# A change to a kernel

A Trainium2 kernel in Tile for eight cores. Each change is traced through the code before it is run; then its result is given, and at the end why.

## The inputs

From the reference program:

~~~python
kernel_name = 'mk_macaron_d1_jaxref_r8_1ba0fc'
_drawn_inputs = setup_float32
def setup_float32(seed: int=0):
    np.random.seed(seed)
    _w = jnp.asarray
    def _L0_attn_setup():
        import jax, jax.numpy as jnp
        import numpy as np
        DIM = 128
        HEADS = 16
        DIM_HEAD = 64
        INNER = HEADS * DIM_HEAD
        EPS = 1e-10
        def safe_softmax(s):
            m = jnp.max(s, axis=-1, keepdims=True)
            e = jnp.exp(s - m)
            return e / (jnp.sum(e, axis=-1, keepdims=True) + EPS)
        key = jax.random.key(0)
        ks = jax.random.split(key, 6)
        B, N = (4, 256)
        x = jax.random.normal(ks[0], (B, N, DIM), dtype=jnp.float32)
        s_in = 1.0 / np.sqrt(DIM)
        s_inner = 1.0 / np.sqrt(INNER)
        Wq = jax.random.uniform(ks[1], (INNER, DIM), jnp.float32, -s_in, s_in)
        Wk = jax.random.uniform(ks[2], (INNER, DIM), jnp.float32, -s_in, s_in)
        Wv = jax.random.uniform(ks[3], (INNER, DIM), jnp.float32, -s_in, s_in)
        Wo = jax.random.uniform(ks[4], (DIM, INNER), jnp.float32, -s_inner, s_inner)
        bo = jax.random.uniform(ks[5], (DIM,), jnp.float32, -s_inner, s_inner)
        return {'x': x, 'Wq': Wq, 'Wk': Wk, 'Wv': Wv, 'Wo': Wo, 'bo': bo}
    _L0_attn_in = _L0_attn_setup()
    def _L0_ffn_setup():
        import jax, jax.numpy as jnp
        import numpy as np
        TOP_K = 8
        key = jax.random.key(0)
        k0, k1, k2, k3, k4 = jax.random.split(key, 5)
        B, S, D, E, F = (4, 256, 128, 64, 96)
        scale = 0.02
        return {'hidden_states': jax.random.normal(k0, (B, S, D), dtype=jnp.float32), 'gate_w': jax.random.normal(k1, (E, D), dtype=jnp.float32) * scale, 'gate_proj': jax.random.normal(k2, (E, D, F), dtype=jnp.float32) * scale, 'up_proj': jax.random.normal(k3, (E, D, F), dtype=jnp.float32) * scale, 'down_proj': jax.random.normal(k4, (E, F, D), dtype=jnp.float32) * scale}
    _L0_ffn_in = _L0_ffn_setup()
    _d = {'L0_attn_x': _L0_attn_in['x'], 'L0_attn_Wq': _L0_attn_in['Wq'], 'L0_attn_Wk': _L0_attn_in['Wk'], 'L0_attn_Wv': _L0_attn_in['Wv'], 'L0_attn_Wo': _L0_attn_in['Wo'], 'L0_attn_bo': _L0_attn_in['bo'], 'L0_ffn_gate_w': _L0_ffn_in['gate_w'], 'L0_ffn_gate_proj': _L0_ffn_in['gate_proj'], 'L0_ffn_up_proj': _L0_ffn_in['up_proj'], 'L0_ffn_down_proj': _L0_ffn_in['down_proj']}
    _x0 = _d['L0_attn_x']
    _d['L0_attn_x'] = jax.random.normal(jax.random.fold_in(jax.random.key(0), 1), (16, 256, 128), dtype=_x0.dtype)
    del _x0
    return _d
def setup_float32(seed=0):
    import zlib
    import numpy as np
    out = dict(_drawn_inputs(seed))
    spreads = {}
    factors = {'L0_attn_Wq': 4.633,
     'L0_attn_Wk': 4.598,
     'L0_attn_bo': 2.804,
     'L0_ffn_gate_w': 8.0,
     'L0_ffn_gate_proj': 8.0,
     'L0_ffn_up_proj': 8.0,
     'L0_ffn_down_proj': 8.0}
    for name, (base, spread) in spreads.items():
        noise = np.random.default_rng([zlib.crc32(name.encode()), seed]).standard_normal(out[name].shape)
        drawn = base * np.exp(spread * noise) if base else spread * noise
        out[name] = jnp.asarray(drawn.astype(out[name].dtype))
    for name, factor in factors.items():
        out[name] = (out[name] * factor).astype(out[name].dtype)
    return out
def setup_inputs():
    return {k: jnp.asarray(v).astype(jnp.bfloat16) for k, v in setup_float32(0).items()}
~~~

## The kernel

This version passes the check below.

~~~python
from itertools import islice, zip_longest
from concourse import mybir
import concourse.bass as bass
from concourse.masks import make_identity
ACT = mybir.ActivationFunctionType
ALU = mybir.AluOpType
AX = mybir.AxisListType
ET = mybir.EngineType
BF = mybir.dt.bfloat16
F32 = mybir.dt.float32
PSUM = bass.MemoryType.PSUM
NCORES = 8
E, F, D = 64, 96, 128
NJ, NC3 = 16, 3
LN_EPS = 1e-5
SM_EPS = 1e-10
def input_shard_spec():
    return {"L0_attn_x": (("core_a", "core_b", "hbm"), None, None)}
def kernel(tc, ins, outs):
    nc = tc.nc
    out = outs[0][:, :, :]
    ins = {k: v[tuple(slice(None) for _ in v.shape)] for k, v in ins.items()}
    x_in = ins["L0_attn_x"]
    wg_in = ins["L0_ffn_gate_proj"]
    wu_in = ins["L0_ffn_up_proj"]
    wd_in = ins["L0_ffn_down_proj"]
    with (
        tc.sbuf_pool(name="const", bufs=1) as cp,
        tc.sbuf_pool(name="work", bufs=2) as wp,
        tc.tile_pool(name="psA", bufs=6, space=PSUM) as psA,
        tc.tile_pool(name="psY", bufs=2, space=PSUM) as psY,
        tc.manual_schedule(engines={ET.SP, ET.Activation}),
    ):
        def spdma(out, in_):
            return nc.sync.dma_start(out=out, in_=in_)
        xb = cp.tile([128, 2, 2, D], BF, name="xb")
        for b in range(2):
            spdma(xb[:, b], x_in[b].rearrange("(p c) d -> p c d", c=2))
        gwn = cp.tile([E, D], BF, name="gwn")
        spdma(gwn[:], ins["L0_ffn_gate_w"][:, :])
        wg = cp.tile([128, E * F], BF, name="wg")
        wu = cp.tile([128, E * F], BF, name="wu")
        wd = cp.tile([128, NJ, NC3 * D], BF, name="wd")
        wd_v = wd_in.rearrange("e f d -> (e f d)").rearrange("(j p q) -> p j q", p=128, q=NC3 * D)
        def load_gu(e0, e1):
            for w, src in ((wg, wg_in), (wu, wu_in)):
                spdma(w[:, e0 * F:e1 * F].rearrange("p (e f) -> p e f", f=F),
                      src[e0:e1].rearrange("e d f -> d e f"))
        def load_d(j0, j1):
            spdma(wd[:, j0:j1], wd_v[:, j0:j1])
        load_gu(0, 4)
        load_gu(4, 12)
        load_gu(12, 24)
        load_gu(24, 32)
        load_d(0, 3)
        load_gu(32, 40)
        warm = cp.tile([128, 1], F32, name="warm")
        nc.vector.memset(warm[:], 0.0)
        nc.scalar.activation(warm[:], warm[:], ACT.Silu)
        id32 = cp.tile([128, 128], F32, name="id32")
        make_identity(nc, id32[:])
        idb = cp.tile([128, 128], BF, name="idb")
        nc.scalar.copy(idb[:], id32[:])
        onec = cp.tile([128, 1], BF, name="onec")
        nc.vector.memset(onec[:], 1.0)
        mhalf = cp.tile([128, 1], F32, name="mhalf")
        nc.vector.memset(mhalf[:], -0.5)
        ones1 = cp.tile([1, 128], BF, name="ones1")
        nc.vector.memset(ones1[:], 1.0)
        vt = [cp.tile([128, 2, 16, 65], BF, name=f"v{b}") for b in range(2)]
        for b in range(2):
            nc.gpsimd.memset(vt[b][:, :, :, 64:65], 1.0)
        gwT = cp.tile([128, E], F32, name="gwT")
        zz = cp.tile([128, 512], BF, name="zz")
        nc.vector.memset(zz[:], 0.0)
        for _ in range(11):
            pz = psA.tile([128, 512], F32, name="pz", tag="a")
            nc.tensor.matmul(pz[:], lhsT=zz[:, 0:128], rhs=zz[:], start=True, stop=True)
        pace = [1]
        def W(k):
            for _ in range(k * pace[0]):
                yield
        NS = 4
        sel = cp.tile([E, 4 * NS, 32], BF, name="sel")
        nc.gpsimd.tensor_copy(sel[:], idb[:E, 0:4 * NS].unsqueeze(2).to_broadcast([E, 4 * NS, 32]))
        def flat(ap):
            return ap.rearrange("p a t -> p (a t)")
        def layernorm(x, xh, C, lw=2):
            st = wp.tile([128, C, 6], F32, name=f"st{C}")
            mv = wp.tile([128, C, 2], F32, name=f"mv{C}")
            for c in range(C):
                nc.vector.bn_stats(st[:, c], x[:, c])
            for c in range(C):
                nc.vector.bn_aggr(mv[:, c], st[:, c])
            rs = wp.tile([128, C], F32, name=f"rs{C}")
            nc.vector.tensor_scalar(rs[:], mv[:, :, 1], LN_EPS, None, ALU.add)
            for k in range(0, C, 2):
                nc.gpsimd.tensor_tensor(out=rs[:, k:k + 2], in0=rs[:, k:k + 2], in1=mhalf[:].to_broadcast([128, 2]),
                                        op=ALU.pow)
            yield from W(lw)
            for c in range(C):
                nc.vector.tensor_scalar(xh[:, c], x[:, c], mv[:, c, 0:1], rs[:, c:c + 1], ALU.subtract, ALU.mult)
        def route_x(x, xT, C, box, lw=2, lx=1):
            xh = wp.tile([128, C, D], F32, name=f"xh{C}")
            yield from layernorm(x, xh, C, lw)
            yield from W(lx)
            xT32 = wp.tile([128, C, 128], F32, name=f"xT32{C}")
            for k in range(0, C, 2):
                pt = psA.tile([128, 2, 128], F32, name="pt", tag="a")
                for c in range(2):
                    nc.tensor.transpose(pt[:, c], xh[:, k + c], id32[:])
                nc.scalar.copy(xT[:, 128 * k:128 * k + 256], flat(pt[:]))
                nc.vector.tensor_copy(xT32[:, k:k + 2], pt[:])
            box.append(xT32)
        def route_w(xT32, C, tagn, post, exp=False, lag=2):
            pl = psA.tile([128, C, E], F32, name="pl", tag="a")
            for c in range(C):
                nc.tensor.matmul(pl[:, c], lhsT=xT32[:, c], rhs=gwT[:], start=True, stop=True)
            lg = wp.tile([128, C, E], F32, name=f"lg{C}")
            nc.vector.tensor_copy(lg[:], pl[:])
            m8 = wp.tile([128, C, 8], F32, name=f"m8{C}")
            lr = wp.tile([128, C, E], F32, name=f"lr{C}")
            nm = wp.tile([128, C], F32, name=f"nm{C}")
            th = wp.tile([128, C, E], F32, name=f"th{C}")
            ee = wp.tile([128, C, E], F32, name=f"ee{C}")
            for c in range(C):
                nc.vector.max(m8[:, c], lg[:, c])
            nc.vector.tensor_scalar(nm[:], m8[:, :, 0], -1.0 if exp else -0.5, None, ALU.mult)
            yield from W(1)
            for c in range(C):
                nc.scalar.activation(th[:, c], lg[:, c], ACT.Exp if exp else ACT.Tanh, bias=nm[:, c:c + 1],
                                     scale=1.0 if exp else 0.5)
                nc.vector.match_replace(lr[:, c], m8[:, c], lg[:, c], -3.0e38)
            nc.vector.tensor_tensor(out=lr[:], in0=lr[:], in1=lg[:], op=ALU.not_equal)
            yield from W(1)
            if exp:
                nc.vector.tensor_tensor(out=ee[:], in0=th[:], in1=lr[:], op=ALU.mult)
            else:
                nc.vector.tensor_scalar(lg[:], th[:], -1.0, 1.0, ALU.mult, ALU.add)
                nc.vector.scalar_tensor_tensor(ee[:], th[:], 1.0, lr[:], ALU.add, ALU.mult)
                for k in range(0, C, 2):
                    nc.vector.reciprocal(lg[:, k:k + 2], lg[:, k:k + 2])
                yield from W(1)
                nc.vector.tensor_tensor(out=ee[:], in0=ee[:], in1=lg[:], op=ALU.mult)
            sm = wp.tile([128, C], F32, name=f"sm{C}")
            nc.vector.tensor_reduce(out=sm[:], in_=ee[:], axis=AX.X, op=ALU.add)
            nc.vector.reciprocal(sm[:], sm[:])
            cw = wp.tile([128, C, E], BF, name=f"cw{C}")
            for c in range(C):
                nc.vector.tensor_scalar(cw[:, c], ee[:, c], sm[:, c:c + 1], 0.5, ALU.mult, ALU.mult)
            yield from W(lag)
            pc = psA.tile([E, C, 128], BF, name="pc", tag="a")
            for c in range(C):
                nc.tensor.transpose(pc[:, c], cw[:, c], idb[:])
            cwT = wp.tile([E, C * 128], BF, name=f"cwT{C}")
            nc.vector.tensor_copy(cwT[:], flat(pc[:]))
            dr = nc.dram_tensor(f"cw_{tagn}", [E, C * 128], BF)
            spdma(dr[:, :], cwT[:])
            post(dr, cwT)
        def spread(dr, wb, j0=0):
            for i in range(4):
                spdma(wb[32 * i:32 * i + 32, j0:], dr[4 * j0 + i::4, :].unsqueeze(0).to_broadcast([32, NJ - j0, 256]))
        def spread_pe(cwT, wb):
            for j in range(0, NS, 2):
                p = psA.tile([128, 2, 256], F32, name="pw2", tag="a")
                for k in range(2):
                    nc.tensor.matmul(p[:, k], lhsT=flat(sel[:, 4 * (j + k):4 * (j + k) + 4]), rhs=cwT[:],
                                     start=True, stop=True)
                nc.vector.tensor_copy(wb[:, j:j + 2], p[:])
        wgv = wg[:].rearrange("p (j i c) -> p j c i", c=NC3, i=128)
        wuv = wu[:].rearrange("p (j i c) -> p j c i", c=NC3, i=128)
        class Ffn:
            def __init__(self, units, xT, wb, y, done, pool_of, sfx="", su_bufs=10, h_bufs=14, early=False):
                self.units, self.xT, self.wb, self.y, self.done = units, xT, wb, y, done
                self.pool_of, self.sfx, self.su_bufs, self.h_bufs, self.early = pool_of, sfx, su_bufs, h_bufs, early
                self.su, self.h = {}, {}
            def gu(self, n, m):
                j, b = self.units[n]
                if m == 0 and n not in self.su:
                    self.su[n] = wp.tile([128, 6, 256], BF, name="su" + self.sfx, bufs=self.su_bufs)
                g = psA.tile([128, 512], F32, name="g", tag="a")
                u = psA.tile([128, 512], F32, name="u", tag="a")
                for w, p in ((wgv, g), (wuv, u)):
                    if b is None:
                        nc.tensor.matmul(p[:], lhsT=w[:, j, m], rhs=self.xT[:], start=True, stop=True)
                    else:
                        for k in range(2):
                            q = 2 * m + k
                            nc.tensor.matmul(p[:, 256 * k:256 * k + 256], lhsT=w[:, 2 * j + q // 3, q % 3],
                                             rhs=self.xT[:, 256 * b:256 * b + 256], start=True, stop=True)
                s = wp.tile([128, 512], BF, name="s", bufs=4)
                nc.scalar.activation(s[:], g[:], ACT.Silu)
                so = flat(self.su[n][:, 2 * m:2 * m + 2])
                if (m == 2 and not (self.early and n < 8 and n % 2)) or (self.early and 3 * n + m < 7):
                    ub = wp.tile([128, 512], BF, name="ub", bufs=3)
                    nc.scalar.copy(ub[:], u[:])
                    (nc.gpsimd if self.early and n < 5 else nc.vector).tensor_mul(so, s[:], ub[:])
                else:
                    nc.vector.tensor_mul(so, s[:], u[:])
            def jb(self, v, i):
                j, b = self.units[v]
                return (j, i) if b is None else (2 * j + i, b)
            def hm(self, v, i):
                jj, bb = self.jb(v, i)
                assert bb + (0 if self.early else 2) in ready
                sv = self.su[v][:, i::2] if self.units[v][1] is None else self.su[v][:, 3 * i:3 * i + 3]
                if (v, i) not in self.h:
                    self.h[v, i] = wp.tile([128, 3, 256], BF, name="h" + self.sfx, bufs=self.h_bufs)
                (nc.gpsimd if self.pool_of(v, i) else nc.vector).tensor_mul(
                    self.h[v, i][:], sv, self.wb[:, bb, jj].unsqueeze(1).to_broadcast([128, 3, 256]))
            def down(self, v, i, c3, t):
                jj, bb = self.jb(v, i)
                if bb not in self.y:
                    self.y[bb] = psY.tile([128, 2, D], F32, name="y", tag="y")
                nc.tensor.matmul(
                    self.y[bb][:, t], lhsT=self.h[v, i][:, c3, 128 * t:128 * t + 128],
                    rhs=wd[:, jj, c3 * D:c3 * D + D],
                    start=(jj == 0 and c3 == 0 and t == 0),
                    stop=(jj == NJ - 1 and c3 == NC3 - 1), skip_group_check=True)
                if jj == NJ - 1 and c3 == NC3 - 1 and t == 1:
                    self.done(bb)
                if c3 == NC3 - 1 and t == 1:
                    del self.h[v, i]
            def run(self, hsched, dlag=0.0, dmin={}):
                N = len(self.units)
                dsched, pool_t = {}, 0.0
                for n in sorted(hsched):
                    for v in hsched[n]:
                        pool_t = max(pool_t, n + 0.3 + (dlag if n < 11 else 0.0))
                        pool_t += 0.7 * (self.pool_of(v, 0) + self.pool_of(v, 1))
                        dsched.setdefault(max(int(pool_t) + 1, dmin.get(v, 0)), []).append(v)
                for n in range(max(max(dsched), N - 1) + 1):
                    downs = [(v, i, c3, t) for v in dsched.get(n, []) for i in range(2)
                             for c3 in range(NC3) for t in range(2)]
                    for m in range(3):
                        if n < N:
                            self.gu(n, m)
                        if m == 0:
                            for v in hsched.get(n, []):
                                self.hm(v, 0)
                                self.hm(v, 1)
                                self.su[v] = None
                        for d in downs[(len(downs) * m) // 3:(len(downs) * (m + 1)) // 3]:
                            self.down(*d)
                        yield
        wnat, wT = {}, {}
        def load_attn_weights():
            for n in ("q", "k", "v"):
                wnat[n] = cp.tile([128, 8, D], BF, name=f"wn{n}")
                spdma(wnat[n][:], ins[f"L0_attn_W{n}"].rearrange("(a p) d -> p a d", p=128))
            wnat["o"] = cp.tile([128, 8, D], BF, name="wno")
            spdma(wnat["o"][:], ins["L0_attn_Wo"].rearrange("p (a d) -> p a d", d=D))
            bo2 = cp.tile([1, 2, D], BF, name="bo2")
            for c in range(2):
                spdma(bo2[:, c], ins["L0_attn_bo"].unsqueeze(0))
            return bo2
        def prep_attn_weights():
            for n in ("q", "k", "v", "o"):
                wT[n] = cp.tile([128, 8, D], BF, name=f"wT{n}")
                for hf in range(2):
                    p = psA.tile([128, 4, D], BF, name="pw", tag="a")
                    for a in range(4):
                        nc.tensor.transpose(p[:, a], wnat[n][:, 4 * hf + a], idb[:])
                    if n == "q":
                        nc.scalar.mul(wT[n][:, 4 * hf:4 * hf + 4], p[:], 0.125)
                    else:
                        nc.scalar.copy(wT[n][:, 4 * hf:4 * hf + 4], p[:])
                    yield
        rl = cp.tile([128, 2, 8, 2, 2], F32, name="rl")
        class Attn:
            def __init__(self, b):
                self.b = b
                self.qk, self.pe, self.o, self.oT = {}, {}, {}, {}
            def pre(self, x):
                b = self.b
                xh = wp.tile([128, 2, D], BF, name="xhb")
                yield from layernorm(x, xh, 2)
                yield from W(1)
                pt = psA.tile([128, 2, 128], BF, name="pta", tag="a")
                for c in range(2):
                    nc.tensor.transpose(pt[:, c], xh[:, c], idb[:])
                self.xT = wp.tile([128, 256], BF, name="xTa")
                nc.vector.tensor_copy(self.xT[:], flat(pt[:]))
                yield from W(1)
                for hp in range(2):
                    self.proj(hp)
                    yield
                for c in range(2):
                    for hf in range(2):
                        self.vproj(c, hf)
                        yield
                self.bias()
                for hp in range(2, 8):
                    self.proj(hp)
                    yield
            def vproj(self, c, hf):
                pv = psA.tile([128, 8, 64], F32, name="pv", tag="a")
                nc.tensor.matmul(flat(pv[:]), lhsT=self.xT[:, 128 * c:128 * c + 128],
                                 rhs=flat(wT["v"][:, 4 * hf:4 * hf + 4]), start=True, stop=True)
                nc.scalar.copy(vt[self.b][:, c, 8 * hf:8 * hf + 8, 0:64], pv[:])
            def bias(self):
                self.po = psY.tile([128, 2, D], F32, name="po", tag="y")
                nc.tensor.matmul(flat(self.po[:]), lhsT=ones1[:], rhs=flat(bo2[:]),
                                 start=True, stop=False, skip_group_check=True)
            def proj(self, hp):
                pqk = psA.tile([128, 2, 256], F32, name="pqk", tag="a")
                nc.tensor.matmul(pqk[:, 0], lhsT=wT["q"][:, hp], rhs=self.xT[:], start=True, stop=True)
                nc.tensor.matmul(pqk[:, 1], lhsT=wT["k"][:, hp], rhs=self.xT[:], start=True, stop=True)
                qk = wp.tile([128, 2, 256], BF, name="qk", bufs=16)
                nc.vector.tensor_copy(qk[:], pqk[:])
                self.qk[hp] = qk
            def scores(self, hp):
                qk = self.qk.pop(hp)
                ss = [psA.tile([128, 2, 256], F32, name=f"s{h}", tag="a") for h in "ab"]
                for kc in range(2):
                    for hh, s in enumerate(ss):
                        r = slice(64 * hh, 64 * hh + 64)
                        nc.tensor.matmul(s[:, kc], lhsT=qk[r, 1, 128 * kc:128 * kc + 128], rhs=qk[r, 0],
                                         start=True, stop=True)
                pe = wp.tile([128, 2, 2, 256], BF, name="pe", bufs=4)
                for hh, s in enumerate(ss):
                    nc.scalar.activation(pe[:, hh], s[:], ACT.Exp)
                self.pe[hp] = pe
            def scores_safe(self, hp):
                qk = self.qk.pop(hp)
                pe = wp.tile([128, 2, 2, 256], BF, name="pe", bufs=4)
                for hh in range(2):
                    r = slice(64 * hh, 64 * hh + 64)
                    s = psA.tile([128, 2, 256], F32, name="sq", tag="a")
                    for qc in range(2):
                        nc.tensor.matmul(s[:, qc], lhsT=qk[r, 0, 128 * qc:128 * qc + 128], rhs=qk[r, 1],
                                         start=True, stop=True)
                    nmx = wp.tile([128, 2], F32, name="nmx")
                    nc.vector.tensor_reduce(out=nmx[:], in_=s[:], axis=AX.X, op=ALU.max)
                    nc.vector.tensor_scalar(nmx[:], nmx[:], -1.0, None, ALU.mult)
                    p = wp.tile([128, 2, 256], BF, name="pq")
                    for qc in range(2):
                        nc.scalar.activation(p[:, qc], s[:, qc], ACT.Exp, bias=nmx[:, qc:qc + 1])
                    pT = psA.tile([128, 2, 256], BF, name="pT", tag="a")
                    for kc in range(2):
                        for qc in range(2):
                            nc.tensor.transpose(pT[:, kc, 128 * qc:128 * qc + 128], p[:, qc, 128 * kc:128 * kc + 128],
                                                idb[:])
                    nc.vector.tensor_copy(pe[:, hh], pT[:])
                self.pe[hp] = pe
            def av(self, hp):
                pe = self.pe.pop(hp)
                pav = psA.tile([128, 2, 2, 65], F32, name="pav", tag="a")
                for hh in range(2):
                    for qc in range(2):
                        for kc in range(2):
                            nc.tensor.matmul(pav[:, qc, hh], lhsT=pe[:, hh, kc, 128 * qc:128 * qc + 128],
                                             rhs=vt[self.b][:, kc, 2 * hp + hh], start=(kc == 0), stop=(kc == 1))
                r = rl[:, self.b, hp].unsqueeze(3)
                nc.vector.tensor_scalar(r, pav[:, :, :, 64:65], SM_EPS, None, ALU.add)
                nc.vector.reciprocal(r, r)
                o = wp.tile([128, 2, 2, 64], BF, name="o", bufs=4)
                nc.vector.tensor_mul(o[:], pav[:, :, :, 0:64], r.to_broadcast([128, 2, 2, 64]))
                self.o[hp] = o
            def outt(self, hp):
                o = self.o.pop(hp)
                pot = psA.tile([128, 2, 128], BF, name="pot", tag="a")
                for qc in range(2):
                    nc.tensor.transpose(pot[:, qc], o[:, qc].rearrange("p h d -> p (h d)"), idb[:])
                oT = wp.tile([128, 2, 128], BF, name="oT", bufs=4)
                nc.scalar.copy(oT[:], pot[:])
                self.oT[hp] = oT
            def outp(self, hp):
                oT = self.oT.pop(hp)
                for qc in range(2):
                    nc.tensor.matmul(self.po[:, qc], lhsT=oT[:, qc], rhs=wT["o"][:, hp],
                                     start=False, stop=(hp == 7), skip_group_check=True)
        x1 = cp.tile([128, 2, 2, D], F32, name="x1")
        x2 = cp.tile([128, 2, 2, D], F32, name="x2")
        x3 = [cp.tile([128, 2, D], BF, name=f"x3{b}") for b in range(2)]
        every = [cp.tile([128, 8, 2 * D], BF, name=f"every{b}") for b in range(4)]
        xTs = [cp.tile([128, 512], BF, name=f"xT{i}") for i in range(2)]
        wbs = [cp.tile([128, 2, NJ, 256], BF, name="wb")] * 2
        jobs = []
        ready = set()
        def drive(main, starts={}, speed=1):
            for k, _ in enumerate(main):
                for f in starts.get(k, []):
                    jobs.append(f())
                for _ in range(speed):
                    for g in list(jobs):
                        if next(g, jobs) is jobs:
                            jobs.remove(g)
        rt = [[], []]
        xr = [route_x(xb[:, b], xTs[0][:, 256 * b:256 * b + 256], 2, rt[b]) for b in range(2)]
        for _ in zip_longest(*xr):
            pass
        pg = psA.tile([128, E], BF, name="pg", tag="a")
        nc.tensor.transpose(pg[:], gwn[:], idb[:E, :E])
        nc.vector.tensor_copy(gwT[:], pg[:])
        drs = []
        def start(b):
            cwTs = []
            yield from route_w(rt[b][0], 2, f"a{b}", lambda dr, c: (drs.append(dr), cwTs.append(c)), lag=3)
            if len(drs) == 2:
                load_gu(40, 48)
                for k in range(2):
                    spread(drs[k], wbs[0][:, k], NS)
                load_d(3, 7)
                load_gu(48, 64)
                load_d(7, 16)
            yield
            spread_pe(cwTs[0], wbs[0][:, b])
            ready.add(b)
        bo2 = None
        def aloads():
            nonlocal bo2
            bo2 = load_attn_weights()
            yield
        att = [Attn(b) for b in range(2)]
        def done1(b):
            nc.vector.tensor_add(x1[:, b], y1[b][:], xb[:, b])
            jobs.append(att[b].pre(x1[:, b]))
        y1 = {}
        units1 = [(j, None) for j in range(4)] + [(j, b) for b in range(2) for j in range(2, 8)]
        hs1 = {5: [0], 6: [1], 7: [2], 8: [3], 9: [4], 10: [5, 6], 11: [7, 8], 12: [9], 13: [10], 14: [11], 15: [12, 13],
               16: [14, 15]}
        ffn1 = Ffn(units1, xTs[0], wbs[0], y1, done1,
                   lambda v, i: (i == 0 or v in (2, 10)) and v not in (9, 14, 15), h_bufs=14, early=True).run(hs1, 0.7)
        drive(islice(ffn1, 48), {0: [lambda: start(0), lambda: start(1)], 18: [aloads],
                                 33: [prep_attn_weights]})
        jobs.append(ffn1)
        nc.scalar.activation(warm[:], warm[:], ACT.Exp)
        def route2(b, tag="b"):
            nc.vector.tensor_add(x2[:, b], att[b].po[:], x1[:, b])
            bx = []
            yield from route_x(x2[:, b], xTs[1][:, 256 * b:256 * b + 256], 2, bx, 2 + b, 1 + b)
            yield from W(1 + 2 * b)
            yield from route_w(bx[0], 2, f"{tag}{b}", lambda dr, _: spread(dr, wbs[1][:, b]), exp=(b == 0), lag=2 + 3 * b)
            ready.add(b + 2)
        seq = [(b, hp) for b in range(2) for hp in range(8)]
        def astep(i):
            if i < len(seq):
                att[seq[i][0]].scores(seq[i][1])
            if 1 <= i <= len(seq):
                att[seq[i - 1][0]].av(seq[i - 1][1])
            if 3 <= i < len(seq) + 3:
                att[seq[i - 3][0]].outt(seq[i - 3][1])
            if i >= 4:
                att[seq[i - 4][0]].outp(seq[i - 4][1])
                if seq[i - 4][1] == 7:
                    jobs.append(route2(seq[i - 4][0]))
        def amain():
            for i in range(len(seq)):
                while seq[i][1] not in att[seq[i][0]].qk:
                    yield
                astep(i)
                yield
        def atail():
            for i in range(len(seq), len(seq) + 4):
                astep(i)
                yield
        pace[0] = 2
        drive(amain(), speed=3)
        pace[0] = 1
        ov = out.rearrange("(r b) (p c) d -> b p r c d", b=2, c=2)
        ov = out.rearrange("(r b) (p c) d -> b p r c d", b=2, c=2)
        def send(b, k):
            cc.remote_dma_broadcast_einops(every[k][:], flat(x3[b][:]), remote_sem=cc.sems[k], repeat="R p f -> S p R f")
            cc.wait_inc(cc.sems[k], 16, acquire=[every[k][:]])
            spdma(ov[b], every[k][:].rearrange("p r (c d) -> p r c d", c=2))
        def done2(b):
            nc.vector.tensor_add(x3[b][:], y2[b][:], x2[:, b])
            send(b, b)
        okn = cp.tile([1, 1], mybir.dt.int32, name="okn")
        oks = cp.tile([128, 8], BF, name="oks")
        oka = cp.tile([128, 8, 8], BF, name="oka")
        def check():
            mx = wp.tile([128, 2], F32, name="mx")
            rf = rl[:].rearrange("p b h q k -> p (b h q k)")
            nc.vector.tensor_reduce(out=mx[:, 0:1], in_=rf, axis=AX.X, op=ALU.max)
            nc.vector.tensor_reduce(out=mx[:, 1:2], in_=rf, axis=AX.X, op=ALU.min)
            yield from W(1)
            nc.vector.tensor_scalar(mx[:, 0:1], mx[:, 0:1], 1.0e2, None, ALU.is_le)
            nc.vector.scalar_tensor_tensor(oks[:], mx[:, 1:2].to_broadcast([128, 8]), 1.0e-30,
                                           mx[:, 0:1].to_broadcast([128, 8]), ALU.is_ge, ALU.mult)
            cc.remote_dma_broadcast_einops(oka[:], oks[:], remote_sem=cc.sems[4], repeat="R p f -> S p R f")
            cc.wait_inc(cc.sems[4], 16, acquire=[oka[:]])
            yield from W(12)
            pk = psA.tile([1, 8, 8], F32, name="pk", tag="a")
            nc.tensor.matmul(flat(pk[:]), lhsT=onec[:], rhs=flat(oka[:]), start=True, stop=True)
            okf = wp.tile([1, 1], F32, name="okf")
            nc.vector.tensor_reduce(out=okf[:], in_=flat(pk[:]), axis=AX.X, op=ALU.min)
            nc.vector.tensor_copy(okn[:], okf[:])
        y2 = {}
        units2 = [(j, b) for b in range(2) for j in range(8)]
        hs2 = {2: [0], 3: [1, 2]}
        hs2.update({n + 1: [n] for n in range(3, 16)})
        jobs.append(atail())
        nc.scalar.activation(warm[:], warm[:], ACT.Silu)
        f2 = Ffn(units2, xTs[1], wbs[1], y2, done2, lambda v, i: (i == 0 or v % 4 == 0) and v not in (14, 15))
        def again():
            y2.clear()
            for b in range(2):
                att[b] = Attn(b)
                for _ in att[b].pre(x1[:, b]):
                    pass
                for hp in range(8):
                    att[b].scores_safe(hp)
                    att[b].av(hp)
                    att[b].outt(hp)
                    att[b].outp(hp)
                for _ in route2(b, "c"):
                    pass
            fa = Ffn(units2, xTs[1], wbs[1], y2, lambda b: nc.vector.tensor_add(x3[b][:], y2[b][:], x2[:, b]),
                     lambda v, i: i == 0)
            for _ in fa.run({n + 1: [n] for n in range(16)}):
                pass
            for b in range(2):
                send(b, 2 + b)
        with tc.collective(replica_groups=[list(range(8))], shared_outs=[e[:] for e in every] + [oka[:]], sems=5) as cc:
            drive(f2.run(hs2), {6: [check]})
            assert not jobs
            good = nc.values_load(okn[0:1, 0:1], min_val=0, max_val=128)
            with tc.If(good < 128):
                again()
~~~

## The check

Each version is built for the chip and then run in the instruction-level simulator with its race detector on. The run must end, and the outputs must be finite and agree with the reference within bounds. A version can fail by a data race, a semaphore race, a deadlock, NaN or inf, wrong values, a read of memory that it has not written, or a refusal by the build. The simulator fills memory that was never written with NaN and refuses most reads of bytes that still belong to an earlier tile. Tile gives a tile its slot at its first write; tiles of one tag take their slots in the order in which the code first writes them, while other ready work may be reordered; a deadlock over slots is found when the kernel is built.

## Change 1, to the kernel above

~~~diff
--- before.py
+++ after.py
@@ -269,7 +269,7 @@
         rl = cp.tile([128, 2, 8, 2, 2], F32, name="rl")
         class Attn:
             def __init__(self, b):
-                self.b = b
+                self.b, self.nv = b, 0
                 self.qk, self.pe, self.o, self.oT = {}, {}, {}, {}
             def pre(self, x):
                 b = self.b
@@ -297,6 +297,7 @@
                 pv = psA.tile([128, 8, 64], F32, name="pv", tag="a")
                 nc.tensor.matmul(flat(pv[:]), lhsT=self.xT[:, 128 * c:128 * c + 128],
                                  rhs=flat(wT["v"][:, 4 * hf:4 * hf + 4]), start=True, stop=True)
+                self.nv += 1
                 nc.scalar.copy(vt[self.b][:, c, 8 * hf:8 * hf + 8, 0:64], pv[:])
             def bias(self):
                 self.po = psY.tile([128, 2, D], F32, name="po", tag="y")
@@ -421,7 +422,7 @@
         hs1 = {5: [0], 6: [1], 7: [2], 8: [3], 9: [4], 10: [5, 6], 11: [7, 8], 12: [9], 13: [10], 14: [11], 15: [12, 13],
                16: [14, 15]}
         ffn1 = Ffn(units1, xTs[0], wbs[0], y1, done1,
-                   lambda v, i: (i == 0 or v in (2, 10)) and v not in (9, 14, 15), h_bufs=14, early=True).run(hs1, 0.7)
+                   lambda v, i: (i == 0 or v in (2, 10)) and v not in (9, 14, 15), h_bufs=14, early=True).run(hs1, 1.0)
         drive(islice(ffn1, 48), {0: [lambda: start(0), lambda: start(1)], 18: [aloads],
                                  33: [prep_attn_weights]})
         jobs.append(ffn1)
@@ -447,7 +448,7 @@
                     jobs.append(route2(seq[i - 4][0]))
         def amain():
             for i in range(len(seq)):
-                while seq[i][1] not in att[seq[i][0]].qk:
+                while seq[i][1] not in att[seq[i][0]].qk or (i and att[seq[i - 1][0]].nv < 4):
                     yield
                 astep(i)
                 yield
~~~

### Trace

1. Hunk 1 gives `Attn` a Python counter `nv = 0`. Hunk 2 adds one to it per `vproj`. Hunk 3 raises `dlag` of `ffn1` from 0.7 to 1.0, which moves the `down` matmuls (tags "y" and "h"). Hunk 4 makes `amain` also yield while the previous unit's `nv` is below 4. No shape, pool or semaphore line changes.

2. Hunks 1 and 2 emit no instruction. `__init__` sets `nv` before any `vproj`. `again()` builds new `Attn` objects, so they start from 0, and nothing there reads `nv`. No operand changes.

3. Hunk 3 by hand, from `pool_t = max(pool_t, n + 0.3 + dlag)` for n < 11, plus 0.7 per pool multiply. v0: 6.3 to 7.0, step 8. v1: 8.0, step 9. v2 (two pool multiplies): 8.3 to 9.7, step 10. v3: 10.4, step 11. v4: 11.1, step 12. v5: 12.0, step 13. v6: 12.7, step 13. v7: 13.4, step 14. v8: 14.1, step 15. v9 (none): step 15. v10: 15.5, step 16. v11: 16.2 and v12: 16.9, step 17. v13: 17.6 and v14, v15, step 18. Rounding could put an exact integer one step earlier, which only shortens a lifetime.

4. Does a `down` precede its `hm`, or units change order? `pool_t` never falls, and every step exceeds its `hsched` step. The `start` matmul of v0 (jj 0) therefore remains first in each bank, and jj 15 last. `done1` still comes after all of its sums.

5. Do the 14 "h" slots still suffice? `hm` comes before the downs of its step. Allocated units minus units released in earlier steps: n=10: 7-2=5; n=11: 9-3=6; n=12: 10-4=6; n=13: 11-5=6; n=14: 12-7=5; n=15: 14-8=6; n=16: 16-10=6. Six units take 12 tiles, under 14. The "su" tiles are last read by `hm`, whose steps did not move. No slot cycle arises here.

6. When does attention start? v8 and v9 give 24 downs in step 15, eight per m, so `done1(0)` falls at m=2, k=47, the last item of `islice(ffn1, 48)`. `pre(0)` is appended before that yield and gets one advance in the first drive. `prep_attn_weights`, started at k=33 with eight yields, has written every `wT` by then; `aloads` set `bo2` at k=18.

7. The second drive advances jobs three times per tick, in the order `pre(0)`, `ffn1`. Tick 0 finishes `layernorm` and its next delays while step 16 runs. Tick 1 transposes, copies `xT` and runs `proj(0)`. At tick 2 `astep(0)` runs; then `proj(1)` and two `vproj` follow, so `nv` = 2. Step 18 also ends here, and `done1(1)` appends `pre(1)`.

8. Could `av(0)` read `vt` before it is written? At tick 3 `qk` holds 1, but `nv` is 2, so `att[seq[i - 1][0]].nv < 4` yields. That tick runs the last two `vproj`, then `bias()` and `proj(2)`. At tick 4 `astep(1)` issues `av(0)` after all four V copies in program order, and Tile derives the dependency. The new guard is needed under this delay, and it acts.

9. Can the guard spin for ever? `drive` advances jobs after every yield, and `pre` always reaches four `vproj`. At i=8 it looks at batch 0, already 4. At i=9 it looks at batch 1: `pre(1)` starts at tick 3, needs about nine rounds before projections and twelve after, so it ends near tick 10, while i=8 comes at tick 11. The loop ends.

10. `outp` needs `po`. At i=4, `qk` must hold 4, and `proj(4)` follows `bias()`; i=12 is alike for batch 1. On tag "y" with two slots, the order is y0, y1, po0, po1. po0 (tick 3) follows the `done1(0)` read of y0, and po1 follows the read of y1. Each release is already traced when its slot is wanted.

11. `route2(0)` is appended at i=11 and gets 15 advances up to i=15; it has 16 yields, so it finishes early in `f2`. `hm` at n=2 is k=6, and its `ready` assertion holds. `xTs[1]` is written after about eight yields, before `gu` reads it. The shared `wb` is rewritten only after the last `hm` of `ffn1` (step 16), an order Tile tracks.

12. Riskiest access: `av(0)` on `vt[0]`, closed by the `nv < 4` test. Slots, bank starts and assertions hold, so the forecast is a pass.

Verdict before the run: it passes the check (chance of passing: 94 in 100).

### Result

The version passed the check.

## Why change 1 passed

A near version read memory that it had not written, or went out of bounds:

~~~text
concourse.bass_interp.WorkerFailure: Worker process crashed during simulation: 1 (exit code 1), 2 (exit code 1), 3 (exit code 1), 4 (exit code 1), 5 (exit code 1), 6 (exit code 1), 7 (exit code 1), 8 (exit code 1)
Worker 1 raised RuntimeError: Attempt to read data for sbuf tensor v0_143 (id: 17) accessed memory that's partially uninitialized
(The other workers' errors are in this exception's `raised`, and on stderr.)
~~~

From that version to this one:

~~~diff
--- before.py
+++ after.py
@@ -270,5 +270,5 @@
         class Attn:
             def __init__(self, b):
-                self.b = b
+                self.b, self.nv = b, 0
                 self.qk, self.pe, self.o, self.oT = {}, {}, {}, {}
             def pre(self, x):
@@ -298,4 +298,5 @@
                 nc.tensor.matmul(flat(pv[:]), lhsT=self.xT[:, 128 * c:128 * c + 128],
                                  rhs=flat(wT["v"][:, 4 * hf:4 * hf + 4]), start=True, stop=True)
+                self.nv += 1
                 nc.scalar.copy(vt[self.b][:, c, 8 * hf:8 * hf + 8, 0:64], pv[:])
             def bias(self):
@@ -422,5 +423,5 @@
                16: [14, 15]}
         ffn1 = Ffn(units1, xTs[0], wbs[0], y1, done1,
-                   lambda v, i: (i == 0 or v in (2, 10)) and v not in (9, 14, 15), h_bufs=14, early=True).run(hs1, 1.5)
+                   lambda v, i: (i == 0 or v in (2, 10)) and v not in (9, 14, 15), h_bufs=14, early=True).run(hs1, 1.0)
         drive(islice(ffn1, 48), {0: [lambda: start(0), lambda: start(1)], 18: [aloads],
                                  33: [prep_attn_weights]})
@@ -448,5 +449,5 @@
         def amain():
             for i in range(len(seq)):
-                while seq[i][1] not in att[seq[i][0]].qk:
+                while seq[i][1] not in att[seq[i][0]].qk or (i and att[seq[i - 1][0]].nv < 4):
                     yield
                 astep(i)
~~~

The delicate place is `av(0)` reading `vt[0]`. `astep(1)` issues it, and the old test in `amain` looks only at `qk`, which `proj` fills. `pre` runs `proj(0)` and `proj(1)` before the four `vproj` calls, so a `qk` entry for hp 1 can exist while part of `vt[0]` is unwritten. Tile orders a read after writes already traced; a read traced ahead of its writer finds nothing to depend on, and here the simulator refuses the read of unwritten bytes.

Raising `dlag` moves `done1(0)` to the last item of `islice(ffn1, 48)`, so `pre(0)` starts late enough for that window to open: after the tick that calls `astep(0)`, `qk` holds hp 1 and `nv` is 2. The added condition `(i and att[seq[i - 1][0]].nv < 4)` yields one more tick; the remaining `vproj` calls are then traced before `av(0)`.

The near version lacks the counter and the condition and has `dlag` 1.5. By the same count that delay also puts v8 and v9 in step 15, so `done1(0)` is again at k=47 and `pre(0)` starts at the same place; at `av(0)` the guard is what separates the two versions. Its message names `v0_143` as "partially uninitialized", which fits: the ones column was written by the memset, while the 64 value columns were at least partly not. The message does not name the instruction, but only `av` of batch 0 reads `vt[0]`.

On a chip. No chip run of this version is shown, and a pass in the simulator leaves that open.

The trace in hindsight. The forecast was right. Steps 6 to 8 decided it: `done1(0)` at k=47, `nv` equal to 2 after the tick of `astep(0)`, and the guard yielding once; recounting gives the same. The result settles the doubts on `po`, the "h" slots and the end of the `amain` loop.

Step 5 holds at its peak: "n=15: 14-8=6; n=16: 16-10=6". By the trace's own schedule v7 is downed in step 14 and v8, v9 in step 15, so the units released before n=16 are v0 to v9, ten, and 6 holds; before n=15 they are v0 to v7, eight, and 6 holds. The line therefore stands. Step 11 miscounts in "after about eight yields": with `pace` at 2, `route_x` of batch 0 yields four times in `layernorm` and twice after it, so `xTs[1]` is written after six; its conclusion that the write precedes `gu` is unaffected.

To carry over. When a change delays a producer that a Python generator interleaves with its consumer, check that the consumer's gate counts every buffer it reads: here `qk` alone did not cover `vt`, and Tile by itself does not make a read wait for a write traced after it.
